# A change to a kernel

A Trainium2 kernel in raw Bass. Each change is traced through the code before it is run; then its result is given, and at the end why.

## The inputs

From the reference program:

~~~python
kernel_name = 'mk_sandwich_d2_jaxref_r4_96a8b0'
~~~

The reference program's inputs, by name, type and shape:

~~~text
L0_attn_x: float32 [2, 2048, 256]
L0_attn_w_attn: float32 [768, 256]
L0_attn_w_proj: float32 [256, 256]
L0_ffn_gate_w: float32 [8, 256]
L0_ffn_w1: float32 [8, 256, 704]
L0_ffn_w2: float32 [8, 704, 256]
L0_ffn_w3: float32 [8, 256, 704]
L0_ffn_sw1: float32 [256, 384]
L0_ffn_sw2: float32 [384, 256]
L0_ffn_sw3: float32 [256, 384]
L1_attn_Wq: float32 [256, 256]
L1_attn_Wk: float32 [256, 256]
L1_attn_Wv: float32 [256, 256]
L1_attn_Wo: float32 [256, 256]
L1_attn_G1: float32 [256, 16]
L1_attn_G2: float32 [16, 256]
L1_attn_gamma: float32 [256]
L1_attn_beta: float32 [256]
L1_attn_theta: float32 [16, 1, 16]
L1_ffn_wf: float32 [256, 256]
L1_ffn_uf: float32 [256, 256]
L1_ffn_bf: float32 [256]
L1_ffn_wi: float32 [256, 256]
L1_ffn_ui: float32 [256, 256]
L1_ffn_bi: float32 [256]
L1_ffn_wc: float32 [256, 256]
L1_ffn_uc: float32 [256, 256]
L1_ffn_bc: float32 [256]
L1_ffn_wo: float32 [256, 256]
L1_ffn_uo: float32 [256, 256]
L1_ffn_bo: float32 [256]
L1_ffn_in_c: float32 [256]
~~~

## The kernel

This version passes the check below. Parts that the changes do not touch are left out, as marked.

~~~python
from contextlib import ExitStack, contextmanager
import numpy as np
import concourse.bass as bass
from concourse import mybir
P = 128
F32 = mybir.dt.float32
F16 = mybir.dt.float16
I32 = mybir.dt.int32
ALU = mybir.AluOpType
ACT = mybir.ActivationFunctionType
AX_X = mybir.AxisListType.X
LANES = (0, 1)
# ... lines 13 to 18 stand in the diff
        def sb(name, shape, dt=F32):
            return stack.enter_context(nc.sbuf_tensor(f"{phase}_{name}", list(shape), dt))
        def ps(name, shape):
            return stack.enter_context(nc.psum_tensor(f"{phase}_{name}", list(shape), F32))
        yield sb, ps
def bc(ap, dim, n):
    return ap.unsqueeze(dim).broadcast_to([*ap.shape[:dim], n, *ap.shape[dim:]])
def chunks(ap, k):
    return ap.rearrange("p (k n) -> p k n", k=k)
def kcn(a):
    return a.rearrange("(k p) n -> p k n", p=P)
def semaphores(nc, phase, names):
    return {n: nc.alloc_semaphore(f"{phase}_{n}") for n in names.split()}
# ... lines 32 to 36 left out
def rows(dr, i):
    return dr[i * P:(i + 1) * P, :]
# ... lines 39 to 46 left out
def ln_rstd(e, S, tag, i, ln, half):
    e.wait_ge(S[f"mv{tag}"], i + 1)
    e.tensor_scalar(ln.ve[:], ln.mv[:, 1:2], LN_EPS, None, ALU.add).then_inc(S[f"ve{tag}"], 1)
    e.wait_ge(S[f"ve{tag}"], i + 1)
    if i >= 2:
        e.wait_ge(S[f"ln{tag}"], i - 1)
    e.tensor_tensor(ln.rstd[:], ln.ve[:], half, ALU.pow).then_inc(S[f"rs{tag}"], 1)
# ... lines 54 to 60 stand in the diff
        "ident": np.eye(P),
        "half": np.full((P, 1), -0.5),
        "head_of_16": (p % 64 // 16)[:, None] == np.arange(4),
        "before": p[:, None] < p[None, :],
        "ones": np.ones((P, P)),
        "rank": np.tile(experts - np.arange(experts), (P, 1)),
        "goes_on": np.tile(t > 0, (P, 1)),
        "one_e": np.ones((P, experts)),
        "slot": np.tile(np.arange(slots), (P, 1)),
        "token": p[:, None] + P * np.arange(nt)[None, :] - T // 2,
        "causal": p[:, None] <= p[None, :],
        "row": np.tile(p, (P, 1)),
    }
class Loads:
    def __init__(self, nc, name, pairs):
        self.pairs, self.sem = pairs, nc.alloc_semaphore(name)
    def start(self, e):
        for dst, src in self.pairs:
            e.dma_start(dst, src).then_inc(self.sem, 16)
    def wait(self, e):
        e.wait_ge(self.sem, 16 * len(self.pairs))
def build(nc, A, dram):
    T, C = A["x"].shape
    KC = C // P
# ... lines 85 to 91 stand in the diff
    tables = dram("tables", [T // 2, 2 * C], F32)
    with ExitStack() as keep:
        def sb(name, shape, dt=F32):
            return keep.enter_context(nc.sbuf_tensor(name, list(shape), dt))
        lay = const_layout(T, C, HEADS, E, SLOTS)
        consts = sb("consts", [P, sum(v.shape[1] for v in lay.values())])
        K, at = {}, 0
        for n, v in lay.items():
            K[n] = consts[:, at:at + v.shape[1]]
# ... lines 101 to 113 stand in the diff
            assert E * KC == pieces and E * KF % pieces == 0
            def w13_piece(t):
                n, dst = F // P * P, w13[:, t // KC, t % KC, :]
                first, second = (rows(A["w13"], t + (t // KC + part) * KC) for part in range(2))
                return (dst[:, 0:F], first), (dst[:, F:2 * F - n], second[:, n:F]), (dst[:, 2 * F - n:2 * F], second[:, 0:n])
            def w2_piece(w2, t):
                n = E * KF // pieces
                return (w2[:, t * n:(t + 1) * n, :],
                        A["w2"][t * n * P:(t + 1) * n * P, :].rearrange("(k p) n -> p k n", p=P))
# ... lines 123 to 139 stand in the diff
    RX, RO = 8, 4
    F = A["sw1"].shape[1]
    KF = F // P
    R = 2 * P
# ... lines 144 to 148 left out
    ident, gate = K["ident"], Sw["gateT"]
    outs = " ".join(f"out{r}" for r in range(RO))
    S = semaphores(nc, "wa", f"xa0 xa1 {outs} xno0 xno1 xts0 xts1 w13 set vb_set mv1 rs1 ap1 xnTp xnT k q v k1 km kmg"
                             " qT vb S mx sub exp pTp pTa pTb pv rec yn yTp yT z st2 mv2 ve2 rs2 ln2 xo mv3 rs3 ap3"
                             " x1p x1T lgp lg")
    V = semaphores(nc, "sr", "xt0 xt1 xt2 ha hb hc ga gb gT y yo yst0 yst1 w2"
                             " v e0 e1 x0 x1 pt zero eq hot token rows mm src idx")
    lead = [nc.alloc_semaphore(f"lead{L}") for L in LANES]
    with memory(nc, "wa") as (sb, ps):
# ... lines 158 to 172 left out
        bS, bP, bY = ps("S", [P, KC, 512]), ps("P", [P, 2, 512]), ps("Y", [P, 512])
        bxk, bqv, bZ = ps("xk", [P, 512]), ps("qv", [P, 512]), ps("Z", [P, 512])
    w2 = keep.enter_context(nc.sbuf_tensor("w2", [P, E * (A["w2"].shape[0] // E // P), C], F32))
    slots = [{"xa": keep.enter_context(nc.sbuf_tensor(f"slot_xa{L}", [P, C], F32)),
              "idx": keep.enter_context(nc.sbuf_tensor(f"slot_idx{L}", [P, 1], I32))} for L in LANES]
    bA, bB, bC, bR, pfx, ptot, psrc = bqv, bxk, bS[:, 0], bS[:, 1], bP[:, 0], bP[:, 1], bY
    with memory(nc, "sr") as (sb, ps):
        sw1, sw3, sw2 = (Sw[n] for n in ("sw1", "sw3", "sw2"))
        XT = [Sw[f"xt{r}"] for r in range(3)]
        GT, YO = ([Sw[f"{n}{L}"] for L in LANES] for n in ("g", "yo"))
        m1, m2, top = sb("m1", [P, NT]), sb("m2", [P, NT]), sb("top", [P, NT])
        eq, ex = sb("eq", [P, NT, E]), sb("ex", [P, NT, E])
        pick = [sb("pick0", [P, NT, E]), sb("pick1", [P, NT, E])]
        rest, rs, dm = sb("rest", [P, NT, E]), sb("rs", [P, NT]), sb("dm", [P, NT])
# ... lines 187 to 200 stand in the diff
    for sem in cleared:
        nc.release_semaphore(sem)
    la_tensor, la_vector, la_scalar, la_gpsimd, la_sync, Z = then_attention(X)
    S3 = bS[:].rearrange("p r (h k) -> p (r h) k", k=WIN)
    Y = bY[:, 0:HEADS * (D + 1)]
# ... lines 206 to 216 left out
    def load_tokens(e, g):
# ... lines 218 to 221 left out
        e.dma_start(XT[g % 3][:], kcn(xn1T)[:, :, row0(g):row0(g) + R]).then_inc(V[f"xt{g % 3}"], 16)
    def store_shared(e, g):
        e.wait_ge(V["yo"], g + 1)
        e.dma_start(ysh[row0(g):row0(g) + R, :].rearrange("(q p) c -> p q c", p=P),
                    YO[g % 2][:]).then_inc(V[f"yst{g % 2}"], 16)
    def sync(e):
        for s in range(STEPS):
            for i in tile(s, 0, NT):
# ... lines 230 to 233 left out
                e.dma_start(XA[i % RX][:], rows(A["x"], i)).then_inc(S[f"xa{i % 2}"], 16)
                if i >= 2 and i % 2 == 0 or i == NT - 1:
                    for dst, src in w13_piece((i - 1) // 2):
                        e.dma_start(dst, src).then_inc(S["w13"], 16)
# ... lines 238 to 241 left out
            for i in tile(s, 7, NT):
                e.wait_ge(S["ap3"], i + 1)
                e.dma_start(rows(xn1, i), B[i % 2]["xn1"][:]).then_inc(S[f"xno{i % 2}"], 16)
            for i in tile(s, 8, NT):
                e.wait_ge(S["x1T"], i + 1)
                e.dma_start(kcn(xn1T)[:, :, i * P:(i + 1) * P], B[i % 2]["x1T"][:]).then_inc(S[f"xts{i % 2}"], 16)
            for i in tile(s, 5, NT):
                e.wait_ge(S["xo"], i + 1)
                e.dma_start(rows(x1, i), XO[i % RO][:]).then_inc(S[f"out{i % RO}"], 16)
# ... lines 251 to 256 left out
        e.wait_ge(S["w13"], 48 * (NT // 2))
# ... lines 258 to 263 left out
        for q in range(EARLY, NG + 2):
            for p in range((q - EARLY) * 2, min((q - EARLY + 1) * 2, PIECES)):
                e.dma_start(*w2_piece(w2, p)).then_inc(V["w2"], 16)
            for g in tile(q, -3, NG):
                load_tokens(e, g)
            for g in tile(q, 2, NG):
                store_shared(e, g)
# ... lines 271 to 279 stand in the diff
            o = e.matmul(out, w[:, k, f * P:(f + 1) * P], XT[g % 3][:, k, :], start=(k == 0), stop=(k == KC - 1))
        return o
    def units(e, g):
        e.wait_ge(V[f"xt{g % 3}"], 16 * (g // 3 + 1))
# ... lines 284 to 290 left out
        if g >= 1:
            e.wait_ge(V["gT"], g)
# ... lines 293 to 296 left out
        up(e, sw3, 2, g, bB[:, R:2 * R]).then_inc(V["hb"], 1)
# ... lines 298 to 302 left out
    def result(e, g):
        e.wait_ge(V["gT"], g + 1)
        if g >= 1:
            e.wait_ge(V["yo"], g)
# ... lines 307 to 319 left out
    def tensor(e):
        first.wait(e)
        for s in range(STEPS):
# ... lines 323 to 337 left out
            for i in tile(s, 4, NT):
# ... lines 339 to 344 left out
                for b in range(NB):
                    at = pair_at(b)
# ... lines 347 to 431 left out
        for q in range(EARLY, NG + 1):
# ... lines 433 to 444 left out
            if q == 3:
                others.wait(e)
                e.wait_ge(V["v"], 15)
                e.matmul(pfx[:, 0:E * NT], K["before"], flat, start=True, stop=True)
                e.matmul(ptot[:, 0:E * NT], K["ones"], flat, start=True, stop=True).then_inc(V["pt"], 1)
# ... lines 450 to 458 stand in the diff
        def then(o):
            nonlocal n
            n += 1
            o.then_inc(V["v"], 1)
            e.wait_ge(V["v"], n)
# ... lines 464 to 466 left out
            then(e.tensor_tensor(eq[:], eq[:], bc(K["rank"], 1, NT), ALU.mult))
# ... lines 468 to 473 left out
        def weigh():
            e.tensor_tensor(ex[:], logits[:], bc(m1[:], 2, E), ALU.subtract).then_inc(V["x0"], 1)
# ... lines 476 to 478 left out
            e.tensor_tensor(dm[:], m2[:], m1[:], ALU.subtract).then_inc(V["x1"], 1)
            e.wait_ge(V["e1"], 1)
            then(e.tensor_tensor(weight[:, 1, :], dm[:], weight[:, 0, :], ALU.mult))
            then(e.tensor_tensor(mask[:], pick[0][:].rearrange("p t e -> p e t"),
                                 pick[1][:].rearrange("p t e -> p e t"), ALU.add))
        def count():
            e.wait_ge(V["pt"], 1)
# ... lines 486 to 500 stand in the diff
                then(e.tensor_reduce(top[:], eq[:], AX_X, ALU.add))
                then(e.tensor_copy(place[:, k, :], top[:]))
                then(e.tensor_scalar(pi[:], place[:, k, :], P - 1, None, ALU.bitwise_and))
                then(e.tensor_copy(row[:, k, :], pi[:]))
# ... lines 505 to 513 stand in the diff
            e.wait_ge(V["ga"], g + 1)
            e.wait_ge(V["gb"], g + 1)
            e.wait_ge(V["hc"], g + 1)
            gt = GT[g % 2]
            e.tensor_tensor(gt[:, 2], gt[:, 2], bB[:, R:2 * R], ALU.mult)
            e.tensor_tensor(gt[:, 0:2], gt[:, 0:2], chunks(bC[:], 2), ALU.mult).then_inc(V["gT"], 1)
        def one_hot_groups(groups):
            for m in groups:
# ... lines 522 to 524 left out
                e.tensor_tensor(d["eq"][:], bc(K["slot"], 1, Q), bc(slot[:, k, t:t + Q], 2, SLOTS),
                                ALU.is_equal).then_inc(V["eq"], 1)
# ... lines 527 to 530 left out
                e.tensor_tensor(d["r"][:], bc(K["row"], 1, Q), bc(row[:, k, t:t + Q], 2, P),
                                ALU.is_equal).then_inc(V["rows"], 1)
        e.memset(B[0]["vb"][:], 0.0).then_inc(S["set"], 1)
        for s in range(STEPS):
            if s == 2:
                first.wait(e)
# ... lines 537 to 616 left out
    def scalar(e):
# ... lines 618 to 633 left out
        for s in range(STEPS):
# ... lines 635 to 678 left out
            for i in tile(s, 3, NT):
# ... lines 680 to 682 left out
                e.copy(B[i % 2]["pT"][:, 0:4, :], chunks(bP[:, 0], 4)).then_inc(S["pTa"], 1)
            for i in tile(s, 4, NT):
# ... lines 685 to 687 left out
                e.copy(B[i % 2]["yT"][:], chunks(bZ[:, 0:C], KC)).then_inc(S["yT"], 1)
# ... lines 689 to 694 left out
        for q in range(EARLY, NG + 1):
            for g in tile(q, 0, NG):
                silu(g)
            if q == NG:
                e.wait_ge(V["src"], 1)
                e.wait_ge(S["w13"], 48 * (NT // 2))
# ... lines 701 to 703 left out
            if q == 2:
                e.wait_ge(V["x0"], 1)
                e.activation(ex[:], ex[:], ACT.Exp).then_inc(V["e0"], 1)
                e.wait_ge(V["x1"], 1)
                e.activation(dm[:], dm[:], ACT.Exp).then_inc(V["e1"], 1)
# ... lines 709 to 717 stand in the diff
        first.wait(e)
        for s in range(STEPS):
            for i in tile(s, 5, NT):
                ln_rstd(e, S, 2, i, B[i % 2]["ln2"], K["half"])
            for i in tile(s, 2, NT):
# ... lines 723 to 726 left out
                e.tensor_tensor(d["km"][:, 1], bc(d["k1"][:], 1, HC), bc(K["head_of_16"], 2, P),
                                ALU.mult).then_inc(S["kmg"], 1)
            for i in tile(s, 5, NT):
# ... lines 730 to 733 left out
                e.tensor_tensor(XO[i % RO][:], B[i % 2]["zn"][:], XA[i % RX][:], ALU.add).then_inc(S["xo"], 1)
# ... lines 735 to 739 left out
        for m in range(G):
            d = hot[m % 2]
            e.wait_ge(V["eq"], m + 1)
# ... lines 743 to 745 left out
            e.tensor_tensor(d["s"][:], d["eq"][:], bc(token[:], 2, SLOTS), ALU.mult).then_inc(V["hot"], 1)
            if m % 2:
                e.wait_ge(V["hot"], m + 1)
                e.tensor_scalar(token[:], token[:], float(Q * P), None, ALU.add).then_inc(V["token"], 1)
# ... lines 750 to 752 left out
        for i in LANES:
            e.tensor_copy(slots[i]["idx"][:], source[:, i:i + 1]).then_inc(V["idx"], 1)
            e.wait_ge(V["idx"], i + 1)
            e.indirect_dma_start(slots[i]["xa"][:], None, xn1,
                                 bass.IndirectOffsetOnAxis(ap=slots[i]["idx"][:, 0:1], axis=0)).then_inc(lead[i], 16)
        ex_gpsimd(e, 2, 4)
        for n in ("h1", "si1", "g1"):
            e.wait_ge(X[n], 1)
        e.wait_ge(X["wb"], 2)
# ... lines 762 to 768 stand in the diff
        block.scalar(scalar)
        block.vector(vector)
        block.gpsimd(gpsimd)
        block.tensor(tensor)
    finish(nc, {f"ex_{n}": v for n, v in X.items()} | {f"la_{n}": v for n, v in Z.items()})
def shared_space(W, space, A, C, KC):
    KF, EW, R, lane = A["sw1"].shape[1] // P, A["gateT"].shape[1], 2 * P, space.shape[1] // 2
    for at, names in ((0, (("gateT", KC, EW), ("xt1", KC, R), ("xt2", KC, R), ("g0", KF, R))),
# ... lines 777 to 780 left out
        assert at <= 2 * lane
TWO_PI = 2 * np.pi
TURN_HI = 6.28125
TURN_MID = float(np.float32(round((TWO_PI - TURN_HI) * 2 ** 21) / 2 ** 21))
# ... lines 785 to 811 stand in the diff
                e.wait_ge(S["idx"], i - 1)
                e.indirect_dma_start(d["xa"][:], None, xn1,
                                     bass.IndirectOffsetOnAxis(ap=d["idx"][:, 0:1], axis=0)).then_inc(S[f"xa{i % 2}"], 16)
        def sync(e, i0, i1):
# ... lines 816 to 821 stand in the diff
            if i1 is None:
                e.wait_ge(S["cst"], 16 * TURNS)
        def fetch(e, i, k, done):
            if i >= 2:
                e.wait_ge(S["h1"], i - 1)
            if i == 1:
                e.wait_ge(V["yo"], NG)
                for L in LANES:
                    e.wait_ge(V[f"yst{L}"], 16 * (NG // 2))
            x = e.value_load(expert[0:1, i:i + 1], min_val=0, max_val=E - 1)
            dst, src = lane_w[:, i % 2, k:k + 1], w13[:, bass.ds(x, 1), k, :]
            (e.tensor_copy(dst, src) if k else e.copy(dst, src)).then_inc(S[done], 1)
        def up(e, i, at, out):
# ... lines 835 to 843 stand in the diff
                            e.wait_ge(S["wa"], i + 1)
                            e.wait_ge(S["wb"], i + 1)
                        if i >= 1:
                            e.wait_ge(S[f"g{half}"], i)
# ... lines 848 to 853 left out
                        o.then_inc(S[f"h{half}"], 1)
                    if half == 0:
                        for i in tile(s, 1, SLOTS):
                            d = B[i % 2]
                            e.wait_ge(S[f"xa{i % 2}"], 16 * (i // 2 + 1))
                            if i >= 1:
                                e.wait_ge(S["xT"], i)
# ... lines 861 to 863 left out
                        for i in tile(s, 3, SLOTS):
                            gT = B[i % 2]["gT"]
                            y = e.value_load(expert[0:1, i:i + 1], min_val=0, max_val=E - 1)
                            e.wait_ge(S["g1"], i + 1)
                            if i >= 1:
                                e.wait_ge(S["yo"], i)
# ... lines 870 to 873 left out
        def copies(e, s):
            for i in tile(s, 1, SLOTS):
# ... lines 876 to 878 left out
                e.copy(B[i % 2]["xT"][:], chunks(xb[:, 0:C], KC)).then_inc(S["xT"], 1)
                fetch(e, i, 0, "wa")
            for i in tile(s, 3, SLOTS):
# ... lines 882 to 884 left out
                e.copy(B[i % 2]["yo"][:], yb[:, 0:C]).then_inc(S["yo"], 1)
        def scalar(e, s0, s1):
            if s0 == 0:
                later.wait(e)
            elif s0 == 2:
                e.wait_ge(S["pos"], 1)
            for s in range(s0, STEPS if s1 is None else s1):
                for i in tile(s, 2, SLOTS):
                    d = B[i % 2]
                    for half, (c0, c1) in enumerate(PART):
                        n = (c1 - c0) * P
                        e.wait_ge(S[f"h{half}"], i + 1)
                        if i >= 2:
                            e.wait_ge(S["y"], i - 1)
                        o = e.activation(d["gT"][:, c0:c1], chunks(hb[2 * half][:, 0:n], c1 - c0), ACT.Silu)
                        if half:
                            o = e.activation(d["gT"][64:P, FULL], hb[2][0:64, n:n + P], ACT.Silu)
# ... lines 902 to 907 stand in the diff
                    e.wait_ge(S["red"], u + 1)
                    if u >= 1:
                        e.wait_ge(S["cst"], 16 * u)
                    e.activation(cs[:], red[:], ACT.Sin).then_inc(S["cs"], 1)
# ... lines 912 to 918 stand in the diff
                    for x, quarter in enumerate((0.25, 0.0)):
                        o = e.activation(trn[:, x], ang[:], ACT.Copy, scale=float(1 / TWO_PI), bias=quarter)
                    o.then_inc(S["trnq"], 1)
        def less(e, part, src, done):
            e.scalar_tensor_tensor(red[:], trn[:], -part, src, ALU.mult, ALU.add).then_inc(S[done], 1)
        def vector(e):
            e.tensor_scalar(pos[:], K["token"][:, 0:TURNS], float(T // 2), None, ALU.add).then_inc(S["pos"], 1)
            for s in range(STEPS):
                for i in tile(s, 1, SLOTS):
                    fetch(e, i, 1, "wb")
                for i in tile(s, 2, SLOTS):
                    d = B[i % 2]
                    for half, (c0, c1) in enumerate(PART):
                        n = (c1 - c0) * P
                        g = d["gT"][:, c0:c1]
                        e.wait_ge(S[f"si{half}"], i + 1)
                        o = e.tensor_tensor(g, g, chunks(hb[2 * half + 1][:, 0:n], c1 - c0), ALU.mult)
# ... lines 936 to 941 stand in the diff
                    e.wait_ge(S["trn"], u + 1)
                    if u >= 1:
                        e.wait_ge(S["cs"], u)
                    less(e, TURN_HI, bc(ang[:], 1, 2), "hi")
                for u in turn(s, 5):
                    e.wait_ge(S["hi"], u + 1)
# ... lines 948 to 953 stand in the diff
                    e.wait_ge(S["ahead"], u + 1)
                    e.tensor_scalar(red[:], red[:], PI_BELOW, -PI_BELOW, ALU.min, ALU.max).then_inc(S["red"], 1)
# ... lines 956 to 967 stand in the diff
    W |= {"bias": sb("bias", [P, 3, KC]), "c_start": sb("c_start", [P, KC]), "bo": sb("bo_row", [P, C])}
    return W, ([(W[n][:], kcn(A[n])) for n in names]
               + [(W["bias"][:, g, :], A[n]) for g, n in enumerate(("bf", "bi", "bc"))]
               + [(W["c_start"][:], A["in_c"]), (W["bo"][:], A["bo"].partition_broadcast(P))])
# ... lines 972 to 981 left out
def norm_scale(e, S, tag, i, ln, half, columns):
    n = columns * i
    e.wait_ge(S[f"mv{tag}"], 2 * i + 2)
    e.tensor_scalar(ln.ve[:], ln.mv[:, 1:2], LN_EPS, None, ALU.add).then_inc(S[f"rs{tag}"], 1)
# ... lines 986 to 988 left out
    e.tensor_tensor(ln.rs[:], ln.ve[:], half, ALU.pow).then_inc(S[f"rs{tag}"], 1)
    if columns == 3:
        e.wait_ge(S[f"rs{tag}"], n + 2)
        e.tensor_scalar(ln.nm[:], ln.mv[:, 0:1], ln.rs[:, 0:1], -1.0, ALU.mult, ALU.mult).then_inc(S[f"rs{tag}"], 1)
# ... lines 993 to 999 stand in the diff
    NT = T // P
    PAIRS = NT // 2
    G = ("f", "i", "c")
    ident = K["ident"]
# ... lines 1004 to 1007 left out
    S = semaphores(nc, "la", f"{dma} {ln} zero g1p g1T g12p g12 uc0 b0 bias y0 y1 x2 xnTp xnT qkp qks vgp v th gt qr kr"
                             " tq tk qT kT en em0 em1 em2 em3 O oT U st z y ga xo wTp wT gfi nfi fi gc nc ig fc cc uo"
                             " ucb o hb h ho hc hl fx0 fx1 fx2 fx3 fst0 fst1 fh1 fh3 fs fg fy fo")
    with memory(nc, "la") as (sb, ps):
        early = []
        def first(name, shape):
            early.append(int(np.prod(shape[1:])))
            return sb(name, shape)
        wqk, wvg, wo, g1, g2, gamma, beta = (W[n] for n in ("wqk", "wvg", "wo", "g1", "g2", "gamma", "beta"))
        sw1, sw3, sw2 = (Sw[n] for n in ("sw1", "sw3", "sw2"))
# ... lines 1018 to 1046 left out
        gates = Loads(nc, "l_gates", pairs)
        c0, bo = w["c_start"], w["bo"]
        bG, bH, bE = ps("G", [P, 512]), ps("H", [P, 512]), ps("E", [P, 4, 512])
        bX, bO = ps("X", [P, 512]), ps("O", [P, 512])
        STEPS = NT + 14
        def at(i):
# ... lines 1053 to 1058 left out
            return (bE[:, 0], bE[:, 3], bE[:, 2, 0:C]) if j < 6 and j % 2 else (bG[:], bH[:], bO[:, C:2 * C])
        def pair(s, lag):
            t = s - lag
            return (t // 2,) if t >= 0 and t % 2 == 0 and t // 2 < PAIRS else ()
# ... lines 1063 to 1073 stand in the diff
            r0 = at(NT - LATE + j)
            e.dma_start(FX[j % 4][:], kcn(xn1T)[:, :, r0:r0 + P]).then_inc(S[f"fx{j % 4}"], 16)
        def sync(e, ahead):
            if ahead:
# ... lines 1078 to 1081 left out
            for s in range(STEPS):
# ... lines 1083 to 1086 left out
                for i in tile(s, 0, NT):
# ... lines 1088 to 1093 left out
                    e.dma_start(d["ys"][:], rows2(ysh, i)).then_inc(S[f"ys{L}"], 16)
                    if i >= 2:
                        e.wait_ge(S["x2"], i - 1)
                    e.dma_start(d["xa"][:], rows2(x1, i)).then_inc(S[f"xa{L}"], 16)
                if s == 4:
                    gates.start(e)
                for j in late(s - 1):
                    e.wait_ge(S["fo"], j + 1)
                    e.dma_start(rows2(ysh, NT - LATE + j), FO[j % 2][:]).then_inc(S[f"fst{j % 2}"], 16)
                for u in pair(s, 2):
                    if u >= 2:
                        e.wait_ge(S["kr"], 2 * u - 2)
                    e.dma_start(CS[u % 2][:].rearrange("p x c -> p (x c)"), rows(tables, u)).then_inc(S[f"cs{u % 2}"], 16)
# ... lines 1107 to 1202 left out
        def late_units(e, j):
# ... lines 1204 to 1206 left out
            for w_up, bank, done in zip((sw1, sw3), late_banks(j), ("fh1", "fh3")):
                for f in range(SK):
                    for k in range(KC):
                        o = e.matmul(bank[:, f * P:(f + 1) * P], w_up[:, k, f * P:(f + 1) * P], FX[j % 4][:, k, :],
                                     start=(k == 0), stop=(k == KC - 1))
# ... lines 1212 to 1217 stand in the diff
            for k in range(KC):
                o = e.transpose(bX[:, k * P:(k + 1) * P], g1[:, k, :], ident)
            o.then_inc(S["g1p"], 1)
            e.wait_ge(X["yo"], SLOTS)
# ... lines 1222 to 1497 left out
                    e.scalar_tensor_tensor(d["yb"][:], d["yn"][:], n.rs[:], beta[:], ALU.mult,
                                           ALU.add).then_inc(S["ap1"], 1)
# ... lines 1500 to 1516 left out
        def gate_functions(e, t):
# ... lines 1518 to 1521 left out
            for g in range(2):
                for m in range(KC):
                    o = e.activation(d["fi"][:, g * KC + m], bG[:, (g * KC + m) * P:(g * KC + m + 1) * P], ACT.Tanh,
                                     scale=0.5, bias=bs[:, step, g, m:m + 1])
# ... lines 1526 to 1677 left out
        def gpsimd(e):
            half = K["half"]
# ... lines 1680 to 1685 left out
            for s in range(STEPS):
# ... lines 1687 to 1691 left out
                for i in tile(s, 2, NT):
# ... lines 1693 to 1698 left out
                    e.tensor_tensor(X2[i % 8][:], d["zm"][:], d["xa"][:], ALU.add).then_inc(S["x2"], 1)
# ... lines 1700 to 1723 left out
                for u in pair(s, 12):
                    p = H[u % 2]
                    e.wait_ge(S["mvh"], 2 * u + 2)
                    e.tensor_scalar(p["hve"][:], p["hmv"][:, :, 1], LN_EPS, None, ALU.add).then_inc(S["rsh"], 1)
                    e.wait_ge(S["rsh"], 2 * u + 1)
                    if u >= 2:
                        e.wait_ge(S["aph"], u - 1)
                    e.tensor_tensor(p["hrs"][:], p["hve"][:], half.broadcast_to([P, 2]), ALU.pow).then_inc(S["rsh"], 1)
# ... lines 1732 to 1738 stand in the diff
        return np.asarray(given[name])
    def t(name):
        return np.ascontiguousarray(g(name).T)
    def padded(a, shape):
# ... lines 1743 to 1759 left out
def kernel(**given):
# ... lines 1761 to 1763 left out
    arrays, A = {}, {}
    for name, a in inputs(given).items():
        arrays[f"in_{name}"] = a
        A[name] = nc.dram_tensor(f"in_{name}", a.shape, mybir.dt.from_np(a.dtype), kind="ExternalInput").ap()
    shape = given["L0_attn_x"].shape
    A["out"] = nc.dram_tensor("out", [shape[0] * shape[1], shape[2]], F32, kind="ExternalOutput").ap()
    def dram(name, shape, dt):
        return nc.dram_tensor(name, list(shape), dt, kind="Internal").ap()
# ... lines 1772 to 1774 left out
~~~

## The check

Each version is built for the chip and then run in the instruction-level simulator with its race detector on. The run must end, and the outputs must be finite and agree with the reference within bounds. A version can fail by a data race, a semaphore race, a deadlock, NaN or inf, wrong values, a read of memory that it has not written, or a refusal by the build. The simulator fills memory that was never written with NaN and refuses most reads of bytes that still belong to an earlier tile. The race detector takes semaphore waits and drains, with what follows from them, as order. Queue order serves between TensorE's matmuls and transposes, except in the row-tile case below; on another engine it does not order a compute instruction's write after an earlier compute instruction's read, whatever the distance. It also counts as data races, when nothing orders them, two engines on one PSUM bank and 32-partition quadrant, reads included; two matmuls from different row tiles of one tiling mode into one bank and quadrant; and two Pool instructions in which different Q7 cores both read or both write the same 16 partitions, the cores being counted from each operand's start partition. A wait on an engine's compute instruction covers its earlier compute instructions. Most reads of SBUF or PSUM bytes last written under another tensor's name are refused, padding included.

## Change 1, to the kernel above

~~~diff
--- before.py
+++ after.py
@@ -13,6 +13,7 @@
 LN_EPS = 1e-5
 HEADS, WIN = 16, 64
 LATE = 12
+BLOCK = 32
 @contextmanager
 def memory(nc, phase):
     with ExitStack() as stack:
@@ -54,7 +55,7 @@
 def ln_apply(e, S, tag, i, ln, src, out):
     e.wait_ge(S[f"rs{tag}"], i + 1)
     e.tensor_scalar(out, src, ln.mv[:, 0:1], ln.rstd[:, 0:1], ALU.subtract, ALU.mult).then_inc(S[f"ln{tag}"], 1)
-def const_layout(T=4096, C=256, heads=16, experts=8, slots=71):
+def const_layout(T=4096, C=256, heads=16, experts=8, slots=66):
     p, nt = np.arange(P), T // P
     e, t = np.divmod(np.arange(experts * nt), nt)
     return {
@@ -85,7 +86,10 @@
     NT = T // P
     E, F = A["w13"].shape[0] // (2 * C), A["w13"].shape[1]
     KF = -(-F // P)
-    SLOTS = (2 * T + E * (P - 1)) // P
+    SPLIT = P // BLOCK
+    MIXED = -(-E * (SPLIT - 1) // SPLIT)
+    WHOLE = -(-((2 * T + E * (BLOCK - 1)) // BLOCK - E * (SPLIT - 1)) // SPLIT)
+    SLOTS = WHOLE + MIXED
     x1, xn1, ysh = dram("x1", [T, C], F32), dram("xn1", [T, C], F32), dram("ysh", [T, C], F32)
     xn1T = dram("xn1T", [C, T], F32)
     yg = dram("yg", [SLOTS * P, C], F32)
@@ -101,13 +105,17 @@
             at += v.shape[1]
         logits, weight = sb("logits", [P, NT, E]), sb("weight", [P, 2, NT])
         place, source = sb("place", [P, 2, NT], I32), sb("source", [P, SLOTS], I32)
-        expert = sb("expert", [P, SLOTS], I32)
-        W, attention_pairs = attention_weights(sb, A, C, KC)
-        Sw = {n: sb(f"se_{n}", [P, A[n].shape[0] // P, A[n].shape[1]]) for n in ("sw1", "sw3", "sw2")}
+        expert = sb("expert", [P, WHOLE + MIXED * SPLIT], I32)
+        stage = sb("stage", [P, SPLIT, 3 * C])
+        Sw = stage_views(stage, A, (("sw1", "sw1"), ("sw3", "sw3"), ("sw2", "sw2"), ("wo", "Wo"), ("g1", "G1")))
+        W, attention_pairs, again_pairs = attention_weights(sb, A, C, KC)
+        W |= {n: Sw.pop(n) for n in ("wo", "g1")}
+        again_pairs += [(d[n][:], kcn(A[a])) for d, n, a in ((Sw, "sw1", "sw1"), (Sw, "sw3", "sw3"), (Sw, "sw2", "sw2"),
+                                                             (W, "wo", "Wo"), (W, "g1", "G1"))]
         n = sum(lay[k].shape[1] for k in ("ident", "half", "head_of_16"))
         first = Loads(nc, "l_consts", [(consts[:, 0:n], A["consts"][:, 0:n])])
         others = Loads(nc, "l_more", [(consts[:, n:], A["consts"][:, n:])])
-        later = Loads(nc, "l_attention", attention_pairs)
+        later, wide = Loads(nc, "l_attention", attention_pairs), Loads(nc, "l_wide", again_pairs)
         pieces = NT // 2
         with ExitStack() as moe:
             w13 = moe.enter_context(nc.sbuf_tensor("w13", [P, E, KC, 2 * F], F32))
@@ -123,17 +131,19 @@
             lane_w = moe.enter_context(nc.sbuf_tensor("lane_w", [P, 2, KC, 2 * F], F32))
             shared_space(Sw, lane_w[:].rearrange("p l k f -> p (l k f)"), A, C, KC)
             shared = Loads(nc, "l_shared", [(Sw[n][:], kcn(A[n])) for n in ("sw1", "sw3", "sw2", "gateT")])
-            def then_experts(w2, slots, lead, hb, xb, yb, S, V):
-                return experts(nc, xn1, yg, w13, lane_w, w2, slots, lead, source, expert, W["theta"], tables, K, T, C, KC, E,
-                               SLOTS, F, later, hb, xb, yb, V)
+            def then_experts(w2, slots, lead, hb, xb, yb, mb, S, V):
+                return experts(nc, xn1, yg, w13, lane_w, w2, slots, lead, source, expert, W, stage, tables, K, T, C, KC,
+                               E, WHOLE, MIXED, F, later, wide, hb, xb, yb, mb, V)
             def then_attention(X):
                 return attention_recurrence(nc, A, W, Sw, xn1T, x1, ysh, yg, weight, place, tables, K, T, C, KC, E * KC * 2 * F,
-                                            SLOTS, later, X)
+                                            WHOLE, MIXED, later, wide, X)
             local_and_route(nc, A, moe, Sw, x1, xn1, xn1T, ysh, logits, weight, place, source, expert, K, T, C, KC, NT, E,
-                            SLOTS, first, others, shared, later, w13_piece, w2_piece, then_experts, then_attention)
-def local_and_route(nc, A, keep, Sw, x1, xn1, xn1T, ysh, logits, weight, place, source, expert, K, T, C, KC, NT, E, SLOTS,
-                    first, others, shared, later, w13_piece, w2_piece, then_experts, then_attention):
+                            WHOLE, MIXED, first, others, shared, later, w13_piece, w2_piece, then_experts, then_attention)
+def local_and_route(nc, A, keep, Sw, x1, xn1, xn1T, ysh, logits, weight, place, source, expert, K, T, C, KC, NT, E, WHOLE,
+                    MIXED, first, others, shared, later, w13_piece, w2_piece, then_experts, then_attention):
     assert T <= 4096
+    SPLIT = P // BLOCK
+    SLOTS = WHOLE + MIXED
     D = C // HEADS
     NB = HEADS // 2
     HC = 64 // D
@@ -187,14 +197,17 @@
         mask, inc, pos = sb("mask", [P, E, NT]), sb("inc", [P, E * NT]), sb("pos", [P, E, NT])
         tot = sb("tot", [P, E * NT])
         bi, blk, cum, first_row = sb("bi", [P, E], I32), sb("blk", [P, E]), sb("cum", [P, E]), sb("first", [P, E])
-        cmp, se = sb("cmp", [P, SLOTS, E]), sb("se", [P, SLOTS])
+        ends, own_slots, rest_blk = sb("ends", [P, E + 1]), sb("own_slots", [P, E]), sb("rest_blk", [P, E])
+        rest_cum, jump = sb("rest_cum", [P, E]), sb("jump", [P, E])
+        past = eq[:].rearrange("p t e -> p (t e)").rearrange("p (e t) -> p e t", e=E)
+        cmp, se = sb("cmp", [P, WHOLE, E]), sb("se", [P, WHOLE])
         pi, row, slot = sb("pi", [P, NT], I32), sb("row", [P, 2, NT]), sb("slot", [P, 2, NT])
         hot = [{"r": sb(f"r_is{L}", [P, Q, P], F16), "eq": sb(f"slot_is{L}", [P, Q, SLOTS], F16),
                 "s": sb(f"s_is{L}", [P, Q, SLOTS], F16)} for L in LANES]
         token = sb("token", [P, Q])
         flat = mask[:].rearrange("p e t -> p (e t)")
     ex_tensor, ex_vector, ex_scalar, ex_gpsimd, ex_sync, X = then_experts(
-        w2, slots, lead, [bP[:, 0], bP[:, 1], bqv, bxk], bZ, bY, S, V)
+        w2, slots, lead, [bP[:, 0], bP[:, 1], bqv, bxk], bZ, bY, [bS[:, 0], bS[:, 1]], S, V)
     keep.close()
     S |= {"first": first.sem, "keys": keys.sem, "own": own.sem, "others": others.sem, "shared": shared.sem}
     cleared = [*S.values(), *V.values()]
@@ -271,9 +284,9 @@
         e.wait_ge(V["w2"], 16 * PIECES)
         for L in LANES:
             e.wait_ge(V[f"yst{L}"], 16 * (NG // 2))
-        ex_sync(e, 0, SLOTS - 2)
+        ex_sync(e, 0, WHOLE - 2)
         la_sync(e, True)
-        ex_sync(e, SLOTS - 2, None)
+        ex_sync(e, WHOLE - 2, None)
         la_sync(e, False)
     def up(e, w, f, g, out):
         for k in range(KC):
@@ -450,9 +463,9 @@
             for n in hot_groups(q)[1]:
                 sources(e, n)
         e.wait_ge(V["w2"], 16 * PIECES)
-        ex_tensor(e, 2, SLOTS + 2)
+        ex_tensor(e, 2, WHOLE + 2)
         la_tensor(e, True)
-        ex_tensor(e, SLOTS + 2, None)
+        ex_tensor(e, WHOLE + 2, None)
         la_tensor(e, False)
     def vector(e):
         n = 0
@@ -486,15 +499,30 @@
             then(e.tensor_copy(tot[:], ptot[:, 0:E * NT]))
             then(e.tensor_tensor_scan(inc[:], K["goes_on"], tot[:], 0.0, ALU.mult, ALU.add))
             last = inc[:].rearrange("p (e t) -> p e t", e=E)[:, :, NT - 1]
-            then(e.tensor_scalar(bi[:], last, float(P - 1), None, ALU.add))
-            then(e.tensor_scalar(bi[:], bi[:], 7, None, ALU.logical_shift_right))
+            then(e.tensor_scalar(bi[:], last, float(BLOCK - 1), None, ALU.add))
+            then(e.tensor_scalar(bi[:], bi[:], BLOCK.bit_length() - 1, None, ALU.logical_shift_right))
             then(e.tensor_copy(blk[:], bi[:]))
-            then(e.tensor_tensor_scan(cum[:], K["one_e"], blk[:], 0.0, ALU.mult, ALU.add))
-            then(e.tensor_tensor(first_row[:], cum[:], blk[:], ALU.subtract))
-            then(e.tensor_scalar(first_row[:], first_row[:], float(P), None, ALU.mult))
+            then(e.tensor_scalar(bi[:], bi[:], SPLIT.bit_length() - 1, None, ALU.logical_shift_right))
+            then(e.tensor_copy(first_row[:], bi[:]))
+            then(e.tensor_tensor_scan(cum[:], K["one_e"], first_row[:], 0.0, ALU.mult, ALU.add))
+            then(e.memset(ends[:, 0:1], 0.0))
+            then(e.tensor_scalar(ends[:, 1:E + 1], cum[:], float(WHOLE), None, ALU.min))
+            then(e.tensor_tensor(own_slots[:], ends[:, 1:E + 1], ends[:, 0:E], ALU.subtract))
+            then(e.scalar_tensor_tensor(rest_blk[:], own_slots[:], -float(SPLIT), blk[:], ALU.mult, ALU.add))
+            then(e.tensor_tensor_scan(rest_cum[:], K["one_e"], rest_blk[:], 0.0, ALU.mult, ALU.add))
+            then(e.tensor_scalar(first_row[:], ends[:, 0:E], float(P), None, ALU.mult))
+            then(e.tensor_scalar(own_slots[:], own_slots[:], float(P), None, ALU.mult))
+            then(e.tensor_tensor(jump[:], rest_cum[:], rest_blk[:], ALU.subtract))
+            then(e.tensor_scalar(jump[:], jump[:], float(BLOCK), float(WHOLE * P), ALU.mult, ALU.add))
+            then(e.tensor_tensor(jump[:], jump[:], own_slots[:], ALU.subtract))
+            then(e.tensor_tensor(jump[:], jump[:], first_row[:], ALU.subtract))
             then(e.tensor_tensor(inc[:], inc[:], tot[:], ALU.subtract))
             then(e.tensor_tensor(inc[:], inc[:], pfx[:, 0:E * NT], ALU.add))
-            then(e.tensor_tensor(pos[:], inc[:].rearrange("p (e t) -> p e t", e=E), bc(first_row[:], 2, NT), ALU.add))
+            rank = inc[:].rearrange("p (e t) -> p e t", e=E)
+            then(e.tensor_tensor(past, rank, bc(own_slots[:], 2, NT), ALU.is_ge))
+            then(e.tensor_tensor(past, past, bc(jump[:], 2, NT), ALU.mult))
+            then(e.tensor_tensor(pos[:], rank, bc(first_row[:], 2, NT), ALU.add))
+            then(e.tensor_tensor(pos[:], pos[:], past, ALU.add))
         def places():
             for k in range(2):
                 then(e.tensor_tensor(eq[:], pick[k][:], pos[:].rearrange("p e t -> p t e"), ALU.mult))
@@ -505,9 +533,10 @@
                 then(e.tensor_scalar(pi[:], place[:, k, :], 7, None, ALU.logical_shift_right))
                 then(e.tensor_copy(slot[:, k, :], pi[:]))
         def owners():
-            then(e.tensor_tensor(cmp[:], bc(cum[:], 1, SLOTS), bc(K["slot"], 2, E), ALU.is_le))
-            then(e.tensor_reduce(se[:], cmp[:], AX_X, ALU.add))
-            then(e.tensor_scalar(expert[:], se[:], float(E - 1), None, ALU.min))
+            for ends_e, at, n in ((ends[:, 1:E + 1], 0, WHOLE), (rest_cum[:], WHOLE, MIXED * SPLIT)):
+                then(e.tensor_tensor(cmp[:, 0:n], bc(ends_e, 1, n), bc(K["slot"][:, 0:n], 2, E), ALU.is_le))
+                then(e.tensor_reduce(se[:, 0:n], cmp[:, 0:n], AX_X, ALU.add))
+                then(e.tensor_scalar(expert[:, at:at + n], se[:, 0:n], float(E - 1), None, ALU.min))
             then(e.tensor_copy(token[:], K["token"][:, 0:Q]))
             e.memset(hot[0]["r"][:], 0.0).then_inc(V["zero"], 1)
         def gated(g):
@@ -709,9 +738,9 @@
         e.wait_ge(V["yo"], NG)
         for L in LANES:
             e.wait_ge(V[f"yst{L}"], 16 * (NG // 2))
-        ex_scalar(e, 2, SLOTS + 2)
+        ex_scalar(e, 2, WHOLE + 2)
         la_scalar(e, True)
-        ex_scalar(e, SLOTS + 2, None)
+        ex_scalar(e, WHOLE + 2, None)
         la_scalar(e, False)
     def gpsimd(e):
         e.memset(B[1]["vb"][:], 0.0).then_inc(S["set"], 1)
@@ -762,7 +791,7 @@
         e.wait_ge(X["yst0"], 16)
         for sem in cleared:
             e.sem_clear(sem)
-        ex_gpsimd(e, 4, SLOTS)
+        ex_gpsimd(e, 4, WHOLE)
         la_gpsimd(e)
     with nc.Block() as block:
         block.sync(sync)
@@ -785,27 +814,57 @@
 TURN_LO = float(TWO_PI - TURN_HI - TURN_MID)
 TO_INT = 1.5 * 2 ** 23
 PI_BELOW = float(np.nextafter(np.float32(np.pi), np.float32(0)))
-def experts(nc, xn1, yg, w13, lane_w, w2, slots, lead, source, expert, theta, tables, K, T, C, KC, E, SLOTS, F, later, hb, xb,
-            yb, V):
+def stage_views(stage, A, names):
+    flat, at, views = stage[:].rearrange("p j n -> p (j n)"), 0, {}
+    for name, a in names:
+        k, n = A[a].shape[0] // P, A[a].shape[1]
+        views[name] = chunks(flat[:, at:at + k * n], k)
+        at += k * n
+    assert at <= flat.shape[1]
+    return views
+def mixed_space(W, C, KC, KF, F):
+    a, b = (W[n][:].rearrange("p k n -> p (k n)") for n in ("wqk", "wvg"))
+    return {"g": a[:, 0:F], "yo": a[:, 0:C], "xT": chunks(a[:, F:F + KC * P], KC),
+            "gT": chunks(b[:, 0:KF * P], KF), "xa": b[:, KF * P:KF * P + C]}
+def experts(nc, xn1, yg, w13, lane_w, w2, slots, lead, source, expert, W, stage, tables, K, T, C, KC, E, SLOTS, MIXED, F, later,
+            wide, hb, xb, yb, mb, V):
     KF = -(-F // P)
     FULL = F // P
     assert F % P == 64
     S = semaphores(nc, "ex", "idx xTp xT h0 h1 si0 si1 g0 g1 y yo yst0 yst1 wa wb"
-                             " pos ang trnq trn hi mid lo ahead red cs cst")
+                             " pos ang trnq trn hi mid lo ahead red cs cst"
+                             " mpad midx mxa mxTp mxT mst mread mh0 mh1 msi0 msi1 mg0 mg1 mgTp mgTa mgTb my myo myst")
     S |= {f"xa{L}": lead[L] for L in LANES}
     NG = 2 * ((T // 2 - LATE // 2 * P) // (2 * P))
     with memory(nc, "ex") as (sb, _):
         B = [slots[L] | {n: sb(f"{n}{L}", s) for n, s in (
             ("xT", [P, KC, P]), ("gT", [P, KF, P]), ("yo", [P, C]))} for L in LANES]
+        SPLIT = P // BLOCK
+        M = mixed_space(W, C, KC, KF, F)
+        M["idx"] = sb("midx", [P, 1], I32)
         STEPS = SLOTS + 3
         PART = ((0, 3), (3, FULL))
         TURNS = T // 2 // P
         pos, ang = sb("pos", [P, TURNS]), sb("ang", [P, C])
         trn, red, cs = (sb(n, [P, 2, C]) for n in ("trn", "red", "cs"))
         def turn(s, first):
-            return ((s - first) // 4,) if s >= first and (s - first) % 4 == 0 and (s - first) // 4 < TURNS else ()
+            return ((s - first) // 3,) if s >= first and (s - first) % 3 == 0 and (s - first) // 3 < TURNS else ()
+        HU, TAIL, KH = F // 2, F - FULL * P, KF // 2
+        FILLS = (1, 2, 3, 4, 6, 7)
+        def mixed(s, part):
+            m = (s - 8 - part) // 8
+            return (m,) if s >= 8 + part and (s - part) % 8 == 0 and m < MIXED else ()
+        def fill_of(s):
+            return [(m, n) for n, part in enumerate(FILLS) for m in mixed(s, part)]
         def gpsimd(e, i0, i1):
             for i in range(i0, i1):
+                for m in mixed(i, 0):
+                    if m >= 1:
+                        e.wait_ge(S["mxTp"], m)
+                    e.tensor_copy(M["idx"][:], source[:, SLOTS + m:SLOTS + m + 1]).then_inc(S["midx"], 1)
+                    e.wait_ge(S["midx"], m + 1)
+                    e.indirect_dma_start(M["xa"], None, xn1,
+                                         bass.IndirectOffsetOnAxis(ap=M["idx"][:, 0:1], axis=0)).then_inc(S["mxa"], 16)
                 d = B[i % 2]
                 e.wait_ge(S["xTp"], i - 1)
                 e.tensor_copy(d["idx"][:], source[:, i:i + 1]).then_inc(S["idx"], 1)
@@ -816,6 +875,12 @@
             for i in range(i0, SLOTS if i1 is None else i1):
                 e.wait_ge(S["yo"], i + 1)
                 e.dma_start(rows(yg, i), B[i % 2]["yo"][:]).then_inc(S[f"yst{i % 2}"], 16)
+                for m in mixed(i, 5):
+                    e.wait_ge(S["myo"], m + 1)
+                    e.dma_start(rows(yg, SLOTS + m), M["yo"]).then_inc(S["myst"], 16)
+                if i == SLOTS - 6:
+                    e.wait_ge(S["myst"], 16 * MIXED)
+                    wide.start(e)
                 for u in turn(i, 8):
                     e.wait_ge(S["cs"], u + 1)
                     e.dma_start(rows(tables, u), cs[:].rearrange("p x c -> p (x c)")).then_inc(S["cst"], 16)
@@ -835,9 +900,105 @@
             for k in range(KC):
                 o = e.matmul(out, lane_w[:, i % 2, k, at:at + P], B[i % 2]["xT"][:, k, :], start=(k == 0), stop=(k == KC - 1))
             return o
+        def block(j):
+            return slice(BLOCK * j, BLOCK * j + BLOCK)
+        def fill(e, s):
+            for m, n in fill_of(s):
+                if n % 2:
+                    e.wait_ge(S["mread"], 3 * m + n // 2 + 1)
+                elif m or n:
+                    e.wait_ge(S[("my", "mh0", "mh1")[n // 2]], m + (n > 0))
+                for j in range(SPLIT):
+                    at = SLOTS + SPLIT * m + j
+                    x = e.value_load(expert[0:1, at:at + 1], min_val=0, max_val=E - 1)
+                    if n < 4:
+                        k, a, b = n % 2, n // 2 * HU, HU + n // 2 * (HU + TAIL)
+                        e.tensor_copy(stage[:, j:j + 1, 0:b - a], w13[:, bass.ds(x, 1), k, a:b])
+                        c = F + TAIL + n // 2 * HU
+                        d = F + TAIL + HU if n < 2 else 2 * F
+                        o = e.tensor_copy(stage[:, j:j + 1, b - a:b - a + d - c], w13[:, bass.ds(x, 1), k, c:d])
+                    else:
+                        o = e.tensor_copy(stage[:, j, 0:KH * C].rearrange("p (k n) -> p k n", k=KH),
+                                          w2[:, bass.ds(KF * x + (n - 4) * KH, KH), :])
+                o.then_inc(S["mst"], 1)
+        def mixed_up(e, k, at, n, out):
+            for j in range(SPLIT):
+                o = e.matmul(out[block(j), 0:n], M["xT"][:, k, block(j)], stage[:, j, at:at + n],
+                             start=(k == 0), stop=(k == KC - 1))
+            return o
+        def mixed_products(e, s):
+            for m in mixed(s, 0):
+                e.wait_ge(S["mxa"], 16 * m + 16)
+                if m >= 1:
+                    e.wait_ge(S["myo"], m)
+                for k in range(KC):
+                    o = e.transpose(mb[1][:, k * P:(k + 1) * P], M["xa"][:, k * P:(k + 1) * P], K["ident"])
+                o.then_inc(S["mxTp"], 1)
+            for m, n in fill_of(s):
+                e.wait_ge(S["mst"], len(FILLS) * m + n + 1)
+                if n == 0:
+                    e.wait_ge(S["mxT"], m + 1)
+                if n == 2:
+                    e.wait_ge(S["mg0"], m + 1)
+                if n < 4:
+                    first = HU + n // 2 * TAIL
+                    mixed_up(e, n % 2, 0, first, mb[0])
+                    o = mixed_up(e, n % 2, first, 2 * HU - first, mb[1])
+                else:
+                    if n == 4:
+                        e.wait_ge(S["mgTa"], m + 1)
+                        e.wait_ge(S["mgTb"], m + 1)
+                    for k in range(KH):
+                        c = (n - 4) * KH + k
+                        for j in range(SPLIT):
+                            o = e.matmul(mb[0][block(j), 0:C], M["gT"][:, c, block(j)], stage[:, j, k * C:(k + 1) * C],
+                                         start=(c == 0), stop=(c == KF - 1))
+                o.then_inc(S[("mread", "mh0", "mread", "mh1", "mread", "my")[n]], 1)
+            for m in mixed(s, 5):
+                e.wait_ge(S["mg1"], m + 1)
+                for c in range(FULL):
+                    e.transpose(mb[c // 4][:, c % 4 * P:(c % 4 + 1) * P], M["g"][:, c * P:(c + 1) * P], K["ident"])
+                e.transpose(mb[1][0:64, P:2 * P], M["g"][:, FULL * P:F], K["ident"]).then_inc(S["mgTp"], 1)
+        def mixed_copies(e, s):
+            for m in mixed(s, 0):
+                e.wait_ge(S["mxTp"], m + 1)
+                e.copy(M["xT"], chunks(mb[1][:, 0:C], KC)).then_inc(S["mxT"], 1)
+            for m in mixed(s, 2):
+                e.wait_ge(S["mh0"], m + 1)
+                if m >= 1:
+                    e.wait_ge(S["myst"], 16 * m)
+                e.activation(M["g"][:, 0:HU], mb[0][:, 0:HU], ACT.Silu).then_inc(S["msi0"], 1)
+            for m in mixed(s, 4):
+                e.wait_ge(S["mh1"], m + 1)
+                e.activation(M["g"][:, HU:F], mb[0][:, 0:HU], ACT.Silu).then_inc(S["msi1"], 1)
+            for m in mixed(s, 5):
+                e.wait_ge(S["mgTp"], m + 1)
+                e.copy(M["gT"][:, 0:4], chunks(mb[0], 4)).then_inc(S["mgTa"], 1)
+            for m in mixed(s, 7):
+                e.wait_ge(S["my"], m + 1)
+                e.copy(M["yo"], mb[0][:, 0:C]).then_inc(S["myo"], 1)
+        def mixed_gates(e, s):
+            for m in mixed(s, 2):
+                e.wait_ge(S["msi0"], m + 1)
+                g = M["g"][:, 0:HU]
+                e.tensor_tensor(g, g, mb[1][:, 0:HU], ALU.mult).then_inc(S["mg0"], 1)
+            for m in mixed(s, 4):
+                e.wait_ge(S["msi1"], m + 1)
+                g, tail = M["g"][:, HU:FULL * P], M["g"][:, FULL * P:F]
+                e.tensor_tensor(g, g, mb[1][:, 0:FULL * P - HU], ALU.mult)
+                e.tensor_tensor(tail, tail, mb[0][:, HU:HU + TAIL], ALU.mult).then_inc(S["mg1"], 1)
+            for m in mixed(s, 5):
+                e.wait_ge(S["mgTp"], m + 1)
+                if m == 0:
+                    e.memset(M["gT"][64:P, FULL], 0.0).then_inc(S["mpad"], 1)
+                    e.wait_ge(S["mpad"], 1)
+                e.tensor_copy(M["gT"][:, 4:FULL], chunks(mb[1][:, 0:(FULL - 4) * P], FULL - 4))
+                e.tensor_copy(M["gT"][0:64, FULL], mb[1][0:64, P:2 * P]).then_inc(S["mgTb"], 1)
         def tensor(e, s0, s1):
             for s in range(s0, STEPS if s1 is None else s1):
                 for half in range(2):
+                    if half:
+                        mixed_products(e, s)
                     for i in tile(s, 2, SLOTS):
                         if half == 0:
                             e.wait_ge(S["xT"], i + 1)
@@ -902,6 +1063,7 @@
                         o.then_inc(S[f"si{half}"], 1)
                         if half == 0:
                             copies(e, s)
+                            mixed_copies(e, s)
                 if s < 2 or s == STEPS - 1:
                     copies(e, s)
                 for u in turn(s, 7):
@@ -912,7 +1074,7 @@
                 for u in turn(s, 3):
                     if u >= 1:
                         e.wait_ge(S["hi"], u)
-                    e.activation(ang[:], theta[:], ACT.Copy, scale=pos[:, u:u + 1]).then_inc(S["ang"], 1)
+                    e.activation(ang[:], W["theta"][:], ACT.Copy, scale=pos[:, u:u + 1]).then_inc(S["ang"], 1)
                     e.wait_ge(S["ang"], u + 1)
                     if u >= 1:
                         e.wait_ge(S["lo"], u)
@@ -936,6 +1098,8 @@
                         if half:
                             o = e.tensor_tensor(d["gT"][0:64, FULL], d["gT"][64:P, FULL], hb[2][64:P, n:n + P], ALU.mult)
                         o.then_inc(S[f"g{half}"], 1)
+                        if half == 0:
+                            mixed_gates(e, s)
                 for u in turn(s, 4):
                     e.wait_ge(S["trnq"], u + 1)
                     e.tensor_scalar(trn[:], trn[:], TO_INT, TO_INT, ALU.add, ALU.subtract).then_inc(S["trn"], 1)
@@ -948,6 +1112,7 @@
                     less(e, TURN_MID, red[:], "mid")
                     e.wait_ge(S["mid"], u + 1)
                     less(e, TURN_LO, red[:], "lo")
+                fill(e, s + 1)
                 for u in turn(s, 6):
                     e.wait_ge(S["lo"], u + 1)
                     e.tensor_scalar(red[:, 0], red[:, 0], float(np.pi / 2), None, ALU.add).then_inc(S["ahead"], 1)
@@ -956,12 +1121,11 @@
         return tensor, vector, scalar, gpsimd, sync, S
 def attention_weights(sb, A, C, KC):
     W = {n: sb(f"la_{n}", s) for n, s in (
-        ("wqk", [P, KC, 2 * C]), ("wvg", [P, KC, 2 * C]), ("wo", [P, KC, C]),
-        ("g1", [P, KC, P]), ("g2", [P, C]),
+        ("wqk", [P, KC, 2 * C]), ("wvg", [P, KC, 2 * C]), ("g2", [P, C]),
         ("gamma", [P, C]), ("beta", [P, C]), ("theta", [P, C]))}
-    return W, ([(W[n][:], kcn(A[a])) for n, a in (("wqk", "Wqk"), ("wo", "Wo"), ("g1", "G1"))]
-               + [(W["wvg"][:, :, 0:C], kcn(A["Wv"])), (W["g2"][:], A["G2"])]
-               + [(W[n][:], A[n].partition_broadcast(P)) for n in ("gamma", "beta", "theta")])
+    return W, ([(W["g2"][:], A["G2"])]
+               + [(W[n][:], A[n].partition_broadcast(P)) for n in ("gamma", "beta", "theta")]), [
+        (W["wqk"][:], kcn(A["Wqk"])), (W["wvg"][:, :, 0:C], kcn(A["Wv"]))]
 def recurrence_weights(sb, A, C, KC):
     names = ("wf", "wi", "wc", "wo", "uf", "ui", "uc", "uo")
     W = {n: sb(n, [P, KC, C]) for n in names}
@@ -993,7 +1157,7 @@
 def norm_apply(e, S, tag, i, ln, src, dst):
     e.wait_ge(S[f"rs{tag}"], 3 * i + 3)
     e.activation(dst, src, ACT.Identity, scale=ln.rs[:, 0:1], bias=ln.nm[:, 0:1]).then_inc(S[f"ap{tag}"], 1)
-def attention_recurrence(nc, A, W, Sw, xn1T, x1, ysh, yg, weight, place, tables, K, T, C, KC, ROOM, SLOTS, later, X):
+def attention_recurrence(nc, A, W, Sw, xn1T, x1, ysh, yg, weight, place, tables, K, T, C, KC, ROOM, SLOTS, MIXED, later, wide, X):
     CH = 4
     HD = C // HEADS
     HALF = T // 2
@@ -1063,11 +1227,13 @@
         def matrices_read(e):
             e.wait_ge(X["wa"], SLOTS)
             e.wait_ge(X["wb"], SLOTS)
+            e.wait_ge(X["mst"], 6 * MIXED)
         def experts_end(e):
             e.wait_ge(X["y"], SLOTS)
             e.wait_ge(X["cst"], 16 * (HALF // P))
             for L in LANES:
                 e.wait_ge(X[f"yst{L}"], 16 * ((SLOTS + 1 - L) // 2))
+            e.wait_ge(X["myst"], 16 * MIXED)
         def late_rows(e, j):
             if j >= 4:
                 e.wait_ge(S["fh3"], j - 3)
@@ -1212,6 +1378,7 @@
                 o.then_inc(S[done], 1)
         def tensor(e, ahead):
             if ahead:
+                wide.wait(e)
                 late_units(e, 0)
                 return
             late_units(e, 1)
@@ -1732,7 +1899,7 @@
                 for u in pair(s, 13):
                     if s >= DRAIN and u < PAIRS - 1:
                         result(e, u)
-        S |= {"later": later.sem, "gates": gates.sem}
+        S |= {"later": later.sem, "wide": wide.sem, "gates": gates.sem}
         return tensor, vector, scalar, gpsimd, sync, S
 def inputs(given):
     def g(name):
~~~

### Trace

1. Hunks in order.
 - `BLOCK = 32`; `slots=66`; `WHOLE`, `MIXED`, `SPLIT` replace the old `SLOTS` formula.
 - `stage` [P, 4, 3C] becomes the home of `sw1/sw3/sw2/wo/g1` views; a `wide` load is added; `expert` has WHOLE + 4·MIXED columns.
 - Routing: 32-row blocks, `ends`, `own_slots`, `rest_cum`, `jump`, and `past`, which aliases `eq`.
 - Ranges `SLOTS±2` become `WHOLE±2` on sync, tensor, scalar and gpsimd.
 - `experts`: mixed slots with banks `mb` = `bS[:,0]`, `bS[:,1]`, buffers `M` inside `wqk`/`wvg`, new semaphores `m*`, `fill` on Vector, stores on sync; `turn` steps by 3 instead of 4.
 - `attention_weights` split; `matrices_read` and `experts_end` gain waits; tensor gains `wide.wait(e)`; `wide.sem` joins `S`.

2. Counts. With T = 4096 and E = 8, (8192 + 248)//32 = 263 blocks; E·3 = 24, so MIXED = 6; 239/4 rounds up to 60, so WHOLE = 60 and SLOTS = 66, matching `slots=66`. Do the remaining blocks fit in 24? If the floors sum to at most 60, each expert leaves at most 3, so 24. If the clamp at 60 acts, at most 263 − 240 = 23 are left. They fit.

3. Mapping of a rank to a row. Whole rows are first_row + rank; past `own_slots·P`, `jump` = BLOCK·(rest_cum − rest_blk) + 60·128 − own − first_row is added. The sum is then 7680 + 32·(earlier blocks) + (rank − own). `expert` columns from WHOLE use `rest_cum <= slot index`, the owner of each block. `past` overwrites `eq` before `places()` rewrites it; every op goes through `then`, so order holds. Consistent.

4. Column arithmetic of `fill`. `F % P == 64`, and `PART` with the transposes is consistent with FULL = 5, F = 704, HU = 352, TAIL = 64. Fills 0/1 copy 0:352 and 768:1120; fills 2/3 copy 352:768 and 1120:1408. `w13_piece` puts second[640:704] at 704:768 and second[0:640] at 768:1408. So `mb[0]` columns 352:416 hold second[640:704], which `tail` multiplies, and 288 columns land in `mb[1]`. The stage width is 704 of 768, or KH·C = 768 for `w2`. Right values, and each output fits one bank.

5. PSUM accumulation. Each block j writes partitions 32j to 32j+31 with all 128 rows, so it owns its quadrant. The Trainium skill's PSUM page makes the `first_mm` zero region the bank times the written quadrants, so block j's start does not clear another block's bits. Between fills 0 and 1 nothing else writes `mb`; the transposes of `xa` and `g` fall outside open groups. Closed.

6. Bank reuse. Can the transposes for m+1 overwrite `mb[1]` early? `mg0` gates fill 2, `mg1` gates the `g` transposes, `mgTa`/`mgTb` gate fill 4, and `myo` gates the next m. `la_tensor(e, True)` may reuse the `bS` banks, but `wide.wait(e)` follows sync's `wait_ge(S["myst"], 16 * MIXED)`, which follows every `myo`.

7. `M` buffers: `g` and `yo` share `wqk[0:256]`; the Silu for m ≥ 1 waits `myst` 16·m. `gT[64:P, FULL]` is zeroed once at m = 0 under `mpad`. `xa` is refilled after `mxTp` m. `wide.start` at i = 54 comes after the last mixed store at i = 53. Ordered.

8. The step of `turn` from 4 to 3. Which places use it? Scalar `turn(s, 3)` and `turn(s, 7)`, Vector `turn(s, 4)` to `turn(s, 6)`, and sync `turn(i, 8)`. `cs` is a single buffer, and Scalar holds `if u >= 1: e.wait_ge(S["cst"], 16 * u)` before its Sin. Does the store it needs come in time?

9. Scalar runs turn 0 at s = 7 and increments `cs` to 1. Sync stores turn 0 at i = 8, since (8 − 8)//3 = 0. Each sync trip begins with `e.wait_ge(S["yo"], i + 1)`, so the trip i = 8 needs `yo` ≥ 9 before it reaches `e.dma_start(rows(tables, u), ...)`, the only increment of `cst`.

10. `yo` is raised by one in `copies`, in `for i in tile(s, 3, SLOTS)`, on Scalar itself. The body of `tile` is left out; `STEPS = SLOTS + 3` with lag 3 as the last stage, and `tile(s, 0, NT)` as the first, fix it as i = s − lag. So i = 8 is copied at s = 11, and after s = 10 `yo` stands at 8 (i = 0 to 7).

11. With step 3, turn u = 1 falls on Scalar's s = 7 + 3 = 10. There `copies(e, 10)` has raised `yo` to 8, and then `e.wait_ge(S["cst"], 16)` is issued. `cst` is 0, because sync at i = 8 waits for `yo` ≥ 9. That ninth increment stands in Scalar's own stream at s = 11, behind the wait. Scalar waits on sync and sync waits on Scalar.

12. Is this already so with step 4? There turn 1 fell on s = 11, and `copies(e, s)` is issued within the `tile(s, 2)` loop, ahead of `for u in turn(s, 7)`. So `yo` reached 9 at s = 11 before the `cst` wait, and sync passed. The old spacing met the condition with exactly zero steps to spare; the new one is a step short. No other instruction increments `yo` or `cst` in the printed lines.

13. Can another path relieve it? The mixed stores in sync come after the same `yo` wait, and no second engine stores `tables`. The range split does not matter either: s = 10 lies in `ex_scalar(e, 2, WHOLE + 2)` and i = 8 in `ex_sync(e, 0, WHOLE - 2)`. Vector's `fill` and the mixed stages up to s = 10 only wait on earlier steps, so the run does reach this point.

14. Remaining checks in brief. For Vector at turn 1, `cs` ≥ 1 is met by Scalar's s = 7; `hi` and `lo` for Scalar's `turn(s, 3)` at s = 6 come from Vector's s = 5. The stage views stay under the one name `stage`, and `wide` rewrites them before `late_units`.

15. Weighing. The routing, bank and buffer questions all closed. The cycle of steps 9 to 11 is independent of timing and data and is met at the tenth expert step, long before the outputs. The forecast is a hang: Scalar at `cst` ≥ 16, sync at `yo` ≥ 9.

Verdict before the run: it deadlocks (chance of passing: 4 in 100).

### Result

The version deadlocked.

~~~text
DeadlockException: Deadlock detected!
simulate(): machine quiescent with 8 timeline(s) still parked — deadlock:
  Core 0: ACT waits for SP, SP waits for ACT.
  Core 0: ACT is stuck at I-2368 (Activation, kernel.py:1073): ex_cst (Sem214) is 0 and must be >= 16. SP I-491 (DMACopy, kernel.py:886) would add 16, but comes 1 instruction after I-489, where SP is stuck; 15 more instructions would add to it.
  Core 0: SP is stuck at I-489 (DMACopy, kernel.py:877): ex_yo (Sem199) is 8 and must be >= 9. ACT I-2394 (TensorCopy, kernel.py:1046) would add 1, but comes 11 instructions after I-2368, where ACT is stuck; 51 more instructions would add to it.
  Core 0: PE is stuck at I-21403 (EventSemaphore, just before kernel.py:926): ex_mst (Sem220) is 2 and must be >= 3. DVE I-7785 (TensorCopy, kernel.py:919) would add 1, but comes 28 instructions after I-7690, where DVE is stuck; 33 more instructions would add to it.
  Core 0: PL is stuck at I-15681 (TensorCopy, kernel.py:870): ex_xTp (Sem190) is 11 and must be >= 12. PE I-21442 (Matmult, kernel.py:1023) would add 1, but comes 35 instructions after I-21403, where PE is stuck; 48 more instructions would add to it.
  Core 0: DVE is stuck at I-7690 (TensorScalarPtr, kernel.py:1085): ex_cs (Sem213) is 1 and must be >= 2. ACT I-2368 (Activation, kernel.py:1073) would add 1, but ACT is stuck at it; 14 more instructions would add to it.
~~~

## Trying a fix

Steps 9 to 12 found this: ACT's `ex_cst` 0 of 16 and SP's `ex_yo` 8 of 9 are that cycle. With spacing 3, each store must start one trip earlier; moving sync's `turn(i, 8)` to 7 supplies that and leaves the Scalar and Vector stages alone.

~~~diff
--- before.py
+++ after.py
@@ -882,5 +882,5 @@
                     e.wait_ge(S["myst"], 16 * MIXED)
                     wide.start(e)
-                for u in turn(i, 8):
+                for u in turn(i, 7):
                     e.wait_ge(S["cs"], u + 1)
                     e.dma_start(rows(tables, u), cs[:].rearrange("p x c -> p (x c)")).then_inc(S["cst"], 16)
~~~

Before turn u, Scalar at s = 7 + 3u has raised `yo` to 3u + 5, exactly what sync's trip 4 + 3u needs to store turn u - 1. Its `cs` came three steps earlier. The last store falls at trip 52, before 58. Vector's `cs` wait now falls in Scalar's same step, but Scalar needs nothing later from Vector. The mixed slots and the code after them, not yet run to the end, remain the risk. Chance of passing: 77 in 100.

The patched version passed the check.

The run confirms that the cycle is gone, with the 3-step spacing and the mixed slots kept. It was made in the simulator, not on a chip. The patch cures the fault and gives up no part of the change; it leaves no trip to spare. "Each store must start one trip earlier" is too strong: it is the least for a repair on sync's side, and a second `cs` buffer could be another repair (not run).

## Why change 1 failed

A wait never passes if its increment depends on one that sits behind that wait in its own stream. The rule follows from the code and the message. What protected these lines before was the 4-step spacing, which put `copies` for the needed slot ahead of the `cst` wait. The Trainium skill's hang page counts unsatisfiable semaphore waits as a cause of hangs, so a chip would hang too (not run).

The trace in hindsight. Steps 9 to 11 decided it, with the exact values printed later. Step 12 rightly explains the old spacing.

Four slips, none on the deciding path. Step 1 counts gpsimd among the `SLOTS±2` ranges; its call goes from `ex_gpsimd(e, 4, SLOTS)` to `ex_gpsimd(e, 4, WHOLE)`. Step 13 says that `fill` and the mixed stages up to s = 10 "only wait on earlier steps"; `mixed_copies(e, 10)` waits for `mh0`, which the tensor stream raises at its own s = 10, but the run still reaches the cycle. Step 14 says "`hi` and `lo` for Scalar's `turn(s, 3)` at s = 6 come from Vector's s = 5"; `hi` is raised under `turn(s, 4)`, at s = 4, and only `lo` at s = 5. Step 15 says "tenth expert step"; s = 10 is the eleventh, counted from s = 0.

Step 10 inferred the left-out `tile` body; the message's values confirm it. The patched version's pass also settles the routing, bank and aliasing doubts, for the simulator and the drawn inputs only.

To carry over. When a schedule's period changes, recompute for every trip, the first reuse of a buffer included, whether each wait still comes after those increments of its own stream that its counterpart on the other engine needs, the unrelated waits ahead in that queue included.
